# A change to a kernel

A Trainium2 kernel in Tile for eight cores. Each change is traced through the code before it is run; then its result is given, and at the end why.

## The inputs

From the reference program:

~~~python
kernel_name = 'mk_vit_tower_d1_tok_img256_r4_be659f'
~~~

The reference program's inputs, by name, type and shape, before any split over the cores:

~~~text
x: bfloat16 [16, 64, 128, 64]
L0_tok_W: bfloat16 [64, 1152]
L0_attn_Wk: bfloat16 [64, 64]
L0_attn_Wq: bfloat16 [64, 64]
L0_attn_Wv: bfloat16 [64, 64]
L0_attn_Wlr: bfloat16 [64, 1]
L0_attn_blr: bfloat16 [1]
L0_attn_Ws: bfloat16 [2, 64, 64]
L0_attn_bs: bfloat16 [2, 64]
L0_ffn_gate_w: bfloat16 [64, 16]
L0_ffn_gate_b: bfloat16 [16]
L0_ffn_w1: bfloat16 [16, 64, 128]
L0_ffn_w2: bfloat16 [16, 64, 128]
L0_ffn_w3: bfloat16 [16, 128, 64]
~~~

## The kernel

This version passes the check below.

~~~python
import math
import ml_dtypes
import numpy as np
from concourse import mybir
BF = mybir.dt.bfloat16
F16 = mybir.dt.float16
F32 = mybir.dt.float32
ACT = mybir.ActivationFunctionType
OP = mybir.AluOpType
ENG = mybir.EngineType
LR = 0.001
WD = 0.01
EPS_ADAM = 1e-8
LN_EPS = 1e-5
GSCALE = (2.0 / 64.0) * 0.1 * 0.5
NE = 16
NU = 2 * NE
NSEL = 4
def input_shard_spec():
    return {"x": (("core_a", "core_b", "hbm"), None, None, None)}
C_ID, C_CEN, C_J, C_DFT, C_TIE, C_END = 0, 128, 256, 384, 400, 416
def _consts():
    c = np.zeros((128, C_END), np.float32)
    c[:, C_ID : C_ID + 128] = np.eye(128)
    blk = np.kron(np.eye(2), np.ones((64, 64))) / 64.0
    c[:, C_CEN : C_CEN + 128] = np.eye(128) - blk
    c[:, C_J : C_J + 128] = blk
    for g in range(2):
        for f in range(9):
            for p in range(16):
                ang = 2.0 * math.pi * f * p / 16.0
                c[64 * g + f, C_DFT + p] = math.cos(ang) / 4.0
                c[64 * g + 9 + f, C_DFT + p] = -math.sin(ang) / 4.0
    c[:, C_TIE : C_TIE + 16] = -np.arange(16) * 2.0**-20
    return c.astype(np.float16)
def _sel():
    c = np.zeros((32, NSEL, 128), np.float32)
    for e in range(NSEL):
        for b in range(2):
            c[16 * b + e, e, 64 * b : 64 * b + 64] = 1.0
    return c.reshape(32, -1).astype(np.float16)
def kernel(tc, ins, outs):
    nc = tc.nc
    out = outs[0]
    x = ins["x"]
    W = ins["L0_tok_W"]
    Ws = ins["L0_attn_Ws"]
    consts_d = nc.inline_tensor(_consts(), name="consts_tab")
    sel_d = nc.inline_tensor(_sel(), name="sel_tab")
    V, S, P, T = nc.vector, nc.scalar, nc.gpsimd, nc.tensor
    H = [slice(0, 512), slice(512, 1024)]
    HALF = [slice(0, 64), slice(64, 128)]
    with (
        tc.sbuf_pool(name="const", bufs=1) as cp,
        tc.sbuf_pool(name="work", bufs=1) as wp,
        tc.sbuf_pool(name="rot", bufs=2) as rp,
        tc.manual_schedule(engines={ENG.PE, ENG.Activation, ENG.DVE, ENG.Pool}),
    ):
        def ct(shape, name, dt=BF):
            return cp.tile(shape, dt, name=name)
        wt = ct([128, 32, 64], "wt")
        cst = ct([128, C_END], "cst", F16)
        S.dma_start(out=cst[:], in_=consts_d[:, :])
        for g in range(2):
            nc.sync.dma_start(
                out=wt[64 * g : 64 * g + 18, :, :],
                in_=W[32 * g : 32 * g + 32, :].rearrange("d (r c) -> r d c", c=64),
            )
        xt = ct([128, 136, 64], "xt")
        xv = x.rearrange("b c t v -> (b c) t v")
        cuts = [0, 40, 72, 104, 128]
        for a, b in zip(cuts[:-1], cuts[1:]):
            nc.sync.dma_start(out=xt[:, a:b, :], in_=xv[:, a:b, :])
        wc = ct([128, 5, 64], "wc")
        wlr = ct([128, 1], "wlr")
        bsc = ct([128, 2], "bsc")
        blr = ct([128, 1], "blr")
        gw = ct([128, 16], "gw")
        gb = ct([128, 16], "gb")
        for b in range(2):
            S.dma_start(out=wc[HALF[b], 0, :], in_=ins["L0_attn_Wk"][:, :])
        S.preload_act_table_set("natural_log_exp_and_others")
        bdw = ct([128, 5, 128], "bdw")
        junk = ct([128, 512], "junk")
        V.memset(junk[:].bitcast(mybir.dt.uint32), 0)
        P.memset(bdw[:], 0.0)
        for b in range(2):
            P.dma_start(out=wc[HALF[b], 3:5, :], in_=Ws.rearrange("l d e -> d l e"))
        for b in range(2):
            P.dma_start(out=wlr[HALF[b], :], in_=ins["L0_attn_Wlr"][:, :])
        for b in range(2):
            P.dma_start(out=wc[HALF[b], 2, :], in_=ins["L0_attn_Wv"][:, :])
        for b in range(2):
            P.dma_start(out=wc[HALF[b], 1, :], in_=ins["L0_attn_Wq"][:, :])
        for b in range(2):
            P.dma_start(out=bsc[HALF[b], :], in_=ins["L0_attn_bs"].rearrange("l d -> d l"))
        P.dma_start(
            out=blr[:], in_=ins["L0_attn_blr"].rearrange("(a o) -> a o", a=1).to_broadcast([128, 1])
        )
        for b in range(2):
            P.dma_start(out=gw[HALF[b], :], in_=ins["L0_ffn_gate_w"][:, :])
        P.dma_start(
            out=gb[:],
            in_=ins["L0_ffn_gate_b"].rearrange("(a e) -> a e", a=1).to_broadcast([128, 16]),
        )
        w1t = ct([128, NE, 128], "w1t")
        w2t = ct([128, NE, 128], "w2t")
        w3t = ct([128, NE, 64], "w3t")
        selt = ct([32, NSEL, 128], "selt", F16)
        def late_loads():
            P.dma_start(out=selt[:], in_=sel_d[:, :].rearrange("q (e m) -> q e m", m=128))
            for t, n in ((w1t, "L0_ffn_w1"), (w2t, "L0_ffn_w2")):
                for b in range(2):
                    P.dma_start(out=t[HALF[b], :, :], in_=ins[n].rearrange("e d h -> d e h"))
            P.dma_start(out=w3t[:], in_=ins["L0_ffn_w3"].rearrange("e h o -> h e o"))
        ident = cst[:, C_ID : C_ID + 128]
        cen = cst[:, C_CEN : C_CEN + 128]
        jmat = cst[:, C_J : C_J + 128]
        epsc = ct([128, 1], "epsc", F32)
        V.memset(epsc[:], LN_EPS)
        identb = ct([128, 128], "identb")
        V.tensor_copy(out=identb[:], in_=ident)
        nj = ct([128, 128], "nj")
        V.tensor_scalar_mul(out=nj[:], in0=jmat, scalar1=-1.0)
        i2 = ct([64, 128], "i2")
        V.tensor_copy(out=i2[:, 0:64], in_=ident[0:64, 0:64])
        V.tensor_copy(out=i2[:, 64:128], in_=ident[0:64, 0:64])
        weff = ct([128, 16, 64], "weff", F16)
        WkW1 = ct([128, 128], "WkW1")
        W2T = ct([128, 128], "W2T")
        WkT = ct([128, 128], "WkT")
        h16 = wp.tile([128, 1024], F16, name="h16")
        xn = wp.tile([128, 1024], F16, name="xn")
        q16 = wp.tile([128, 1024], F16, name="q16")
        qlo = wp.tile([128, 1024], F16, name="qlo")
        xq = wp.tile([128, 1024], F16, name="xq")
        s1q = wp.tile([128, 1024], F16, name="s1q")
        s2q = wp.tile([128, 1024], F16, name="s2q")
        hcf = wp.tile([128, 1024], F32, name="hcf")
        xn2 = wp.tile([128, 1024], BF, name="xn2")
        with tc.psum_pool(name="pacc", bufs=1) as pacc:
            acc = [pacc.tile([128, 512], F32, name=f"acc{n}") for n in range(2)]
            with tc.psum_pool(name="pw", bufs=1) as pw:
                wps = pw.tile([128, 2, 512], F32, name="wps", tag="wps")
                warm = pw.tile([128, 512], F32, name="warm")
                for _ in range(9):
                    T.matmul(warm[:], lhsT=junk[:, 0:128], rhs=junk[:], start=True, stop=True)
                for d in range(32):
                    for g in range(2):
                        for b in range(2):
                            T.matmul(
                                wps[HALF[b], g, 16 * d : 16 * d + 16],
                                lhsT=wt[64 * g : 64 * g + 18, d, :],
                                rhs=cst[64 * g : 64 * g + 18, C_DFT : C_DFT + 16],
                                start=True,
                                stop=True,
                                tile_position=(64 * g, 64 * b),
                            )
                for _ in range(3):
                    T.matmul(warm[:], lhsT=junk[:, 0:128], rhs=junk[:], start=True, stop=True)
                for g in range(2):
                    src = wps[:, g, :].rearrange("q (d p) -> q d p", p=16)
                    dst = weff[:, :, 32 * g : 32 * g + 32].rearrange("q p d -> q d p")
                    if g == 0:
                        V.tensor_copy(out=dst, in_=src)
                    else:
                        S.activation(out=dst, in_=src, func=ACT.Copy)
                def stage1(q):
                    n, k = divmod(q, 2)
                    for p in range(16):
                        t0 = 32 * q + p
                        for b in range(2):
                            T.matmul(
                                acc[n][HALF[b], 256 * k : 256 * k + 256],
                                lhsT=weff[HALF[b], p, :],
                                rhs=xt[HALF[b], t0 : t0 + 25 : 8, :],
                                start=(p == 0 and k == 0),
                                stop=(p == 15),
                                tile_position=(64 * b, 64 * b),
                                skip_group_check=True,
                            )
                stage1(0)
                for b in range(2):
                    P.tensor_copy(out=bdw[HALF[b], :, HALF[b]], in_=wc[HALF[b], :, :])
                Wk, Wq, Wv, W1, W2 = (bdw[:, i, :] for i in range(5))
                wkv = ct([128, 128], "wkv", F16)
                P.tensor_sub(out=wkv[:], in0=Wk, in1=Wv)
                wlr_rep = ct([128, 128], "wlr_rep")
                P.memset(wlr_rep[:], 0.0)
                for b in range(2):
                    P.tensor_copy(
                        out=wlr_rep[HALF[b], HALF[b]], in_=wlr[HALF[b], :].to_broadcast([64, 64])
                    )
                bcol = ct([128, 2], "bcol", F32)
                P.tensor_copy(out=bcol[:], in_=bsc[:])
                hbcol = ct([128, 2], "hbcol", F32)
                P.tensor_scalar_mul(out=hbcol[:], in0=bsc[:], scalar1=0.5)
                hblr = ct([128, 1], "hblr", F32)
                P.tensor_scalar_mul(out=hblr[:], in0=blr[:], scalar1=0.5)
                late_loads()
                nbd = ct([128, 2, 128], "nbd", F16)
                P.memset(nbd[:], 0.0)
                k_tm = wp.tile([128, 8, 2, 65], BF, name="k_tm")
                x1_tm = wp.tile([128, 8, 2, 65], BF, name="x1_tm")
                P.memset(k_tm[:, :, :, 64:65], 1.0)
                P.memset(x1_tm[:, :, :, 64:65], 1.0)
                wdec = ct([128, 2, 65], "wdec", F32)
                P.tensor_scalar_mul(out=wdec[:, :, 0:64], in0=wc[:, 3:5, :], scalar1=1.0 - LR * WD)
                P.tensor_scalar_mul(out=wdec[:, :, 64], in0=bsc[:], scalar1=1.0 - LR * WD)
                bdg = ct([128, 32], "bdg", F32)
                P.memset(bdg[:], 0.0)
                for b in range(2):
                    P.tensor_copy(out=bdg[HALF[b], 16 * b : 16 * b + 16], in_=gw[HALF[b], :])
                gbias = ct([128, 16], "gbias", F32)
                P.tensor_add(out=gbias[:], in0=gb[:], in1=cst[:, C_TIE : C_TIE + 16])
                def spin(t, k):
                    for _ in range(k):
                        T.matmul(t[:], lhsT=junk[:, 0:128], rhs=junk[:], start=True, stop=True)
                def center(n):
                    S.activation(out=h16[:, H[n]], in_=acc[n][:], func=ACT.Copy)
                    if n == 1:
                        spin(warm2, 2)
                    T.matmul(
                        acc[n][:], lhsT=nj[:], rhs=h16[:, H[n]], start=False, stop=True,
                        skip_group_check=True,
                    )
                    t = rp.tile([128, 512], F16, name="sq")
                    S.activation(out=t[:], in_=acc[n][:], func=ACT.Square)
                    return t
                def rstd(pv):
                    lv = rp.tile([128, 512], F32, name="lv")
                    S.activation(out=lv[:], in_=pv[:], func=ACT.Ln, bias=epsc[:])
                    rs = rp.tile([128, 512], F32, name="rs")
                    S.activation(out=rs[:], in_=lv[:], func=ACT.Exp, scale=-0.5)
                    return rs
                stage1(1)
                stage1(2)
                V.tensor_copy(
                    out=xt[:, 128:136, :], in_=xt[:, 127:128, :].to_broadcast([128, 8, 64])
                )
                sq0 = center(0)
                pv0 = pw.tile([128, 512], F32, name="pv0")
                T.matmul(pv0[:], lhsT=jmat, rhs=sq0[:], start=True, stop=True)
                rs = rstd(pv0)
                V.tensor_mul(out=xn[:, H[0]], in0=acc[0][:], in1=rs[:])
                tp = pw.tile([128, 2, 128], BF, name="tp", tag="warm")
                T.transpose(tp[:, 0, :], Wk, identb)
                T.transpose(tp[:, 1, :], W2, identb)
                stage1(3)
                kk = pw.tile([128, 128], F32, name="kk")
                V.tensor_copy(out=WkT[:], in_=tp[:, 0, :])
                V.tensor_copy(out=W2T[:], in_=tp[:, 1, :])
                T.matmul(kk[:], lhsT=WkT[:], rhs=W1, start=True, stop=True)
                V.tensor_copy(out=WkW1[:], in_=kk[:])
                warm2 = pw.tile([128, 512], F32, name="warm2", tag="wps")
                sq1 = center(1)
                spin(warm2, 2)
                pv1 = pw.tile([128, 512], F32, name="pv1", tag="pv0")
                T.matmul(pv1[:], lhsT=jmat, rhs=sq1[:], start=True, stop=True)
                spin(warm2, 4)
                rs = rstd(pv1)
                S.preload_act_table_set("silu_and_others")
                V.tensor_mul(out=xn[:, H[1]], in0=acc[1][:], in1=rs[:])
            with tc.psum_pool(name="pp", bufs=6) as pp:
                def mm(name, dt=F32):
                    if dt == BF:
                        return pp.tile([128, 8, 128], BF, name=name, tag="mm")
                    return pp.tile([128, 512], F32, name=name, tag="mm")
                x1 = wp.tile([128, 1024], BF, name="x1")
                gg = wp.tile([128, 1024], BF, name="gg")
                da1 = wp.tile([128, 1024], BF, name="da1")
                da2 = wp.tile([128, 1024], BF, name="da2")
                da1_tm = wp.tile([128, 8, 128], BF, name="da1_tm")
                da2_tm = wp.tile([128, 8, 128], BF, name="da2_tm")
                def two(name):
                    return [rp.tile([128, 512], BF, name=name) for _ in range(2)]
                s1, s2, th, d1, d2 = map(two, ("s1", "s2", "th", "d1", "d2"))
                def f_a1(n):
                    t = mm("a1")
                    T.matmul(t[:], lhsT=WkW1[:], rhs=xn[:, H[n]], start=True, stop=True)
                    return t
                def fwd1(n):
                    a1 = f_a1(n)
                    pk = mm("pk")
                    T.matmul(pk[:], lhsT=Wk, rhs=xn[:, H[n]], start=True, stop=True)
                    S.activation(out=s1[n][:], in_=a1[:], func=ACT.Silu, bias=bcol[:, 0:1])
                    V.tensor_add(out=x1[:, H[n]], in0=pk[:], in1=s1[n][:])
                def alr(n):
                    pl = mm("pl")
                    T.matmul(pl[:], lhsT=wlr_rep[:], rhs=xn[:, H[n]], start=True, stop=True)
                    S.activation(out=th[n][:], in_=pl[:], func=ACT.Tanh, bias=hblr[:], scale=0.5)
                def fwd2(n):
                    a2 = mm("a2")
                    T.matmul(a2[:], lhsT=W2, rhs=x1[:, H[n]], start=True, stop=True)
                    S.activation(out=s2[n][:], in_=a2[:], func=ACT.Silu, bias=bcol[:, 1:2])
                    return a2
                def dsilu(out_, a_, l):
                    S.activation(
                        out=out_[:], in_=a_[:], func=ACT.Derivative_silu, bias=bcol[:, l : l + 1]
                    )
                def ktm(n):
                    kt = mm("kt")
                    for j in range(4):
                        T.matmul(
                            kt[:, 128 * j : 128 * j + 128],
                            lhsT=xn[:, 512 * n + 128 * j : 512 * n + 128 * j + 128],
                            rhs=Wk, start=True, stop=True,
                        )
                    V.tensor_copy(
                        out=k_tm[:, 4 * n : 4 * n + 4, :, 0:64],
                        in_=kt[:].rearrange("q (j b d) -> q j b d", j=4, b=2),
                    )
                def pe_tr(src, n, name):
                    t = mm(name, BF)
                    for j in range(4):
                        T.transpose(
                            t[:, j, :], src[:, 512 * n + 128 * j : 512 * n + 128 * j + 128], identb
                        )
                    return t
                pes = []
                def err_a(n):
                    pe = mm("pe")
                    pes.append(pe)
                    T.matmul(pe[:], lhsT=wkv[:], rhs=xn[:, H[n]], start=True, stop=False)
                    T.matmul(pe[:], lhsT=identb, rhs=s1[n][:], start=False, stop=False)
                def err_b(n):
                    T.matmul(pes[n][:], lhsT=identb, rhs=s2[n][:], start=False, stop=True)
                    V.scalar_tensor_tensor(
                        out=gg[:, H[n]], in0=th[n][:], scalar=1.0, in1=pes[n][:],
                        op0=OP.add, op1=OP.mult,
                    )
                def x1tm(n):
                    t = pe_tr(x1, n, "xtr")
                    V.tensor_copy(
                        out=x1_tm[:, 4 * n : 4 * n + 4, :, 0:64],
                        in_=t[:, 0:4, :].rearrange("q j (b d) -> q j b d", b=2),
                    )
                def back1(n):
                    pd = mm("pd")
                    T.matmul(pd[:], lhsT=identb, rhs=gg[:, H[n]], start=True, stop=False)
                    T.matmul(pd[:], lhsT=W2T[:], rhs=da2[:, H[n]], start=False, stop=True)
                    V.tensor_mul(out=da1[:, H[n]], in0=pd[:], in1=d1[n][:])
                mine = wp.tile([64, 2, 65], BF, name="mine")
                def grad(l, xx, dd):
                    pg = mm("pg")
                    for i in range(16):
                        j, b = divmod(i, 2)
                        T.matmul(
                            pg[0:64, 0:65], lhsT=dd[:, j, HALF[b]], rhs=xx[:, j, b, :],
                            start=(i == 0), stop=(i == 15),
                        )
                    V.tensor_copy(out=mine[:, l, :], in_=pg[0:64, 0:65])
                fwd1(0)
                fwd1(1)
                alr(0)
                err_a(0)
                a2_0 = fwd2(0)
                a2_1 = fwd2(1)
                alr(1)
                S.preload_act_table_set("derivative_silu_and_others")
                err_a(1)
                err_b(0)
                x1tm(0)
                err_b(1)
                dsilu(d2[0], a2_0, 1)
                dsilu(d2[1], a2_1, 1)
                ktm(0)
                x1tm(1)
                a1 = f_a1(0)
                dsilu(d1[0], a1, 0)
                V.tensor_mul(out=da2[:, H[0]], in0=gg[:, H[0]], in1=d2[0][:])
                ktm(1)
                a1 = f_a1(1)
                dsilu(d1[1], a1, 0)
                V.tensor_mul(out=da2[:, H[1]], in0=gg[:, H[1]], in1=d2[1][:])
                back1(0)
                back1(1)
                tt = [pe_tr(da2, 0, "tda"), pe_tr(da2, 1, "tda")]
                for n in range(2):
                    S.activation(
                        out=da2_tm[:, 4 * n : 4 * n + 4, :], in_=tt[n][:, 0:4, :], func=ACT.Copy
                    )
                tt = [pe_tr(da1, 0, "tda"), pe_tr(da1, 1, "tda")]
                for n in range(2):
                    V.tensor_copy(out=da1_tm[:, 4 * n : 4 * n + 4, :], in_=tt[n][:, 0:4, :])
                grad(1, x1_tm, da2_tm)
                grad(0, k_tm, da1_tm)
                S.preload_act_table_set("silu_and_others")
                every = wp.tile([64, 8, 130], BF, name="every")
                with tc.collective(
                    replica_groups=[list(range(8))], shared_outs=[every[:]], sems=1
                ) as cc:
                    (recv,) = cc.sems
                    inc = cc.remote_dma_broadcast_einops(
                        every[:], mine[:].rearrange("p l c -> p (l c)"), remote_sem=recv,
                        repeat="R p f -> S p R f",
                    )
                    cc.wait_inc(recv, inc, acquire=[every[:]])
                pqs = []
                for n in range(2):
                    pq = mm("pq")
                    pqs.append(pq)
                    T.matmul(pq[:], lhsT=Wq, rhs=xn[:, H[n]], start=True, stop=True)
                    S.activation(out=q16[:, H[n]], in_=pq[:], func=ACT.Copy)
                    V.tensor_sub(out=qlo[:, H[n]], in0=pq[:], in1=q16[:, H[n]])
                nb = wp.tile([128, 2], F32, name="nb")
                for l in range(2):
                    pgs = mm("pgs")
                    for r in range(8):
                        for b in range(2):
                            T.matmul(
                                pgs[HALF[b], 0:64],
                                lhsT=every[:, r, 65 * l : 65 * l + 64],
                                rhs=identb[0:64, 0:64],
                                start=(r == 0), stop=(r == 7),
                            )
                    for r in range(8):
                        T.matmul(
                            pgs[:, 64:65], lhsT=i2[:], rhs=every[:, r, 65 * l + 64 : 65 * l + 65],
                            start=(r == 0), stop=(r == 7),
                        )
                    gab = rp.tile([128, 65], F32, name="gab")
                    S.activation(out=gab[:], in_=pgs[:, 0:65], func=ACT.Abs)
                    V.tensor_scalar_add(out=gab[:], in0=gab[:], scalar1=EPS_ADAM / GSCALE)
                    V.reciprocal(out=gab[:], in_=gab[:])
                    gs = rp.tile([128, 65], F32, name="gs")
                    V.tensor_mul(out=gs[:], in0=pgs[:, 0:65], in1=gab[:])
                    for b in range(2):
                        s_ = HALF[b]
                        V.scalar_tensor_tensor(
                            out=nbd[s_, l, s_], in0=gs[s_, 0:64], scalar=-LR,
                            in1=wdec[s_, l, 0:64], op0=OP.mult, op1=OP.add,
                        )
                    V.scalar_tensor_tensor(
                        out=nb[:, l : l + 1], in0=gs[:, 64:65], scalar=-LR,
                        in1=wdec[:, l, 64:65], op0=OP.mult, op1=OP.add,
                    )
                def r1(n):
                    a1 = mm("qa1")
                    T.matmul(a1[:], lhsT=nbd[:, 0, :], rhs=q16[:, H[n]], start=True, stop=True)
                    S.activation(out=s1q[:, H[n]], in_=a1[:], func=ACT.Silu, bias=nb[:, 0:1])
                    V.tensor_add(out=xq[:, H[n]], in0=q16[:, H[n]], in1=s1q[:, H[n]])
                def r2(n):
                    a2 = mm("qa2")
                    T.matmul(a2[:], lhsT=nbd[:, 1, :], rhs=xq[:, H[n]], start=True, stop=True)
                    S.activation(out=s2q[:, H[n]], in_=a2[:], func=ACT.Silu, bias=nb[:, 1:2])
                def r3(n):
                    for t in (s1q, s2q):
                        T.matmul(
                            acc[n][:], lhsT=cen, rhs=t[:, H[n]], start=False, stop=True,
                            skip_group_check=True,
                        )
                r1(0)
                r1(1)
                r2(0)
                r2(1)
                for t in (q16, qlo):
                    for n in range(2):
                        T.matmul(
                            acc[n][:], lhsT=cen, rhs=t[:, H[n]], start=False, stop=True,
                            skip_group_check=True,
                        )
                r3(0)
                r3(1)
                sqs = []
                for n in range(2):
                    sq2 = rp.tile([128, 512], F16, name="sq")
                    sqs.append(sq2)
                    S.activation(out=sq2[:], in_=acc[n][:], func=ACT.Square)
                    V.tensor_copy(out=hcf[:, H[n]], in_=acc[n][:])
                S.preload_act_table_set("natural_log_exp_and_others")
            with tc.psum_pool(name="pm", bufs=3) as pm:
                def pair(name):
                    return pm.tile([128, 2, 512], F32, name=name, tag="pair")
                got = cp.tile([128, 2, 8, 512], BF, name="got")
                dispb = [cp.tile([128, NE, 512], BF, name=f"dispb{n}") for n in range(2)]
                h1s, h2s, sls, xss, hids = {}, {}, {}, {}, {}
                def m_sel(e):
                    db = pacc.tile([128, 512], F32, name="db", tag="acc1")
                    T.matmul(db[:], lhsT=selt[:, e, :], rhs=dT[:, H[0]], start=True, stop=True)
                    xs = rp.tile([128, 512], BF, name="xs", bufs=6)
                    V.tensor_mul(out=xs[:], in0=xn2[:, H[0]], in1=db[:])
                    xss[e] = xs
                def m_h1(u):
                    c, e = divmod(u, NE)
                    t = pair("h1")
                    for b in range(2):
                        T.matmul(
                            t[:, b, :], lhsT=w1t[HALF[b], e, :], rhs=xn2[HALF[b], H[c]],
                            start=True, stop=True,
                        )
                    sl = rp.tile([128, 2, 512], BF, name="sl", bufs=4)
                    S.activation(out=sl[:], in_=t[:], func=ACT.Silu)
                    sls[u] = sl
                def m_xs(u):
                    c, e = divmod(u, NE)
                    xs = rp.tile([128, 512], BF, name="xs", bufs=6)
                    P.tensor_mul(out=xs[:], in0=xn2[:, H[c]], in1=dispb[c][:, e, :])
                    xss[u] = xs
                def m_h2(u):
                    c, e = divmod(u, NE)
                    t = pair("h2")
                    for b in range(2):
                        T.matmul(
                            t[:, b, :], lhsT=w2t[HALF[b], e, :], rhs=xss[u][HALF[b], :],
                            start=True, stop=True,
                        )
                    hid = rp.tile([128, 2, 512], BF, name="hid", bufs=4)
                    V.tensor_mul(out=hid[:], in0=t[:], in1=sls[u][:])
                    hids[u] = hid
                def m_w3(u):
                    c, e = divmod(u, NE)
                    for b in range(2):
                        T.matmul(
                            y[c][HALF[b], :], lhsT=w3t[:, e, :], rhs=hids[u][:, b, :],
                            start=False, stop=(e == NE - 1), skip_group_check=True,
                        )
                def m_res(c):
                    for i, t in enumerate((h16, q16, s1q, s2q)):
                        T.matmul(
                            y[c][:], lhsT=ident, rhs=t[:, H[c]], start=(i == 0), stop=False,
                            skip_group_check=True,
                        )
                def finish(c):
                    yb = rp.tile([128, 512], BF, name="yb")
                    S.activation(
                        out=yb[:].rearrange("q (j jj v) -> q jj j v", j=4, jj=2),
                        in_=y[c][:].rearrange("q (jj j v) -> q jj j v", jj=2, j=4), func=ACT.Copy,
                    )
                    pz = pacc.tile([128, 4, 128], BF, name=f"pz{c}", tag=f"acc{c}")
                    for j in range(4):
                        T.transpose(pz[:, j, :], yb[:, 128 * j : 128 * j + 128], identb)
                    yt = wp.tile([128, 2, 4, 64], BF, name=f"yt{c}")
                    V.tensor_copy(
                        out=yt[:].rearrange("q b j d -> q j b d"),
                        in_=pz[:].rearrange("q j (b d) -> q j b d", b=2),
                    )
                    with tc.collective(
                        replica_groups=[list(range(8))], shared_outs=[got[:, c, :, :]], sems=1
                    ) as cc:
                        (recv,) = cc.sems
                        inc = cc.remote_dma_broadcast_einops(
                            got[:, c, :, :], yt[:].rearrange("q b j d -> q (b j d)"),
                            remote_sem=recv, repeat="R p f -> S p R f",
                        )
                        cc.wait_inc(recv, inc, acquire=[got[:, c, :, :]])
                    ov = out.rearrange("rb (v h jj j) d -> h jj v rb (j d)", v=64, h=2, jj=2)
                    for jj in range(2):
                        nc.sync.dma_start(
                            out=ov[c, jj],
                            in_=got[HALF[jj], c, :, :].rearrange("v r (b f) -> v (r b) f", b=2),
                        )
                pv = pair("pv")
                lg = pair("lg")
                for n in range(2):
                    for j in range(4):
                        k = 4 * n + j
                        T.matmul(
                            lg[:, 1, 2 * k : 2 * k + 2],
                            lhsT=sqs[n][:, 128 * j : 128 * j + 128],
                            rhs=cst[:, C_J : C_J + 128 : 64], start=True, stop=True,
                        )
                    T.matmul(pv[:, n, :], lhsT=jmat, rhs=sqs[n][:], start=True, stop=True)
                    for k in range(4 * n, 4 * n + 4):
                        T.matmul(
                            lg[:, 0, 32 * k : 32 * k + 32], lhsT=hcf[:, 128 * k : 128 * k + 128],
                            rhs=bdg[:], start=True, stop=True,
                        )
                wrm = pair("wrm")
                for i in range(8):
                    T.matmul(wrm[:, 0, :], lhsT=junk[:, 0:128], rhs=junk[:], start=True, stop=True)
                NG = 16
                def gt(name, k, dt=F32):
                    return wp.tile([128, NG, k], dt, name=name)
                lt, rt, L, top, z, ez = (
                    gt("lt", 1), gt("rt", 1), gt("L", 16), gt("top", 8), gt("z", 17), gt("ez", 17)
                )
                msk, rd, disp = gt("msk", 16), gt("rd", 1), gt("disp", 16, BF)
                S.activation(out=lt[:, :, 0], in_=lg[:, 1, 0:16], func=ACT.Ln, bias=epsc[:])
                S.activation(out=rt[:], in_=lt[:], func=ACT.Exp, scale=-0.5)
                lv2 = wp.tile([128, 2, 512], F32, name="lv2")
                rs2 = wp.tile([128, 2, 512], F32, name="rs2")
                S.activation(out=lv2[:], in_=pv[:], func=ACT.Ln, bias=epsc[:])
                S.activation(out=rs2[:], in_=lv2[:], func=ACT.Exp, scale=-0.5)
                V.tensor_tensor(
                    out=L[:], in0=lg[:, 0, 0:256].rearrange("q (g e) -> q g e", e=16),
                    in1=rt[:].to_broadcast([128, NG, 16]), op=OP.mult,
                )
                V.tensor_tensor(
                    out=L[:], in0=L[:], in1=gbias[:].unsqueeze(1).to_broadcast([128, NG, 16]),
                    op=OP.add,
                )
                for g in range(NG):
                    V.max(out=top[:, g, :], in_=L[:, g, :])
                V.tensor_tensor(
                    out=z[:, :, 0:16], in0=L[:], in1=top[:, :, 0:1].to_broadcast([128, NG, 16]),
                    op=OP.subtract,
                )
                V.tensor_sub(out=z[:, :, 16], in0=top[:, :, 1], in1=top[:, :, 0])
                S.activation(out=ez[:], in_=z[:], func=ACT.Exp)
                S.preload_act_table_set("silu_and_others")
                V.tensor_tensor(
                    out=msk[:], in0=L[:], in1=top[:, :, 1:2].to_broadcast([128, NG, 16]), op=OP.is_ge
                )
                V.tensor_mul(out=xn2[:, H[0]], in0=acc[0][:], in1=rs2[:, 0, :])
                V.tensor_scalar_add(out=rd[:], in0=ez[:, :, 16:17], scalar1=1.0)
                V.reciprocal(out=rd[:], in_=rd[:])
                V.tensor_mul(out=msk[:], in0=msk[:], in1=ez[:, :, 0:16])
                V.tensor_mul(out=disp[:], in0=msk[:], in1=rd[:].to_broadcast([128, NG, 16]))
                m_h1(0)
                m_h1(1)
                y = [pacc.tile([128, 512], F32, name="y0", tag="acc0"), None]
                m_res(0)
                pdt = pair("pdt")[:, 0, :].bitcast(BF).rearrange("q (k t) -> q k t", k=8)
                for k in range(8):
                    T.transpose(
                        pdt[0:32, k, :],
                        disp[:, 2 * k : 2 * k + 2, :].rearrange("q b e -> q (b e)"), identb,
                    )
                dT = wp.tile([32, 1024], BF, name="dT")
                V.tensor_mul(out=xn2[:, H[1]], in0=acc[1][:], in1=rs2[:, 1, :])
                V.tensor_copy(out=dT[:], in_=pdt[0:32, :, :].rearrange("q k t -> q (k t)"))
                dT_d = nc.dram_tensor("dT_scratch", [32, 1024], BF)
                nc.sync.dma_start(out=dT_d[:, :], in_=dT[:])
                for n in range(2):
                    cut = [NSEL, 8, 12, 16] if n == 0 else [0, 4, 8, 12, 16]
                    for e0, e1 in zip(cut[:-1], cut[1:]):
                        for b in range(2):
                            nc.sync.dma_start(
                                out=dispb[n][HALF[b], e0:e1, :],
                                in_=dT_d[16 * b + e0 : 16 * b + e1, H[n]]
                                .unsqueeze(0)
                                .to_broadcast([64, e1 - e0, 512]),
                            )
                m_sel(0)
                m_h2(0)
                m_sel(1)
                for u in range(NU):
                    if NSEL <= u + 4 < NU:
                        m_xs(u + 4)
                    if u + 2 < NU:
                        m_h1(u + 2)
                    if u + 2 < NSEL:
                        m_sel(u + 2)
                    if u + 1 < NU:
                        m_h2(u + 1)
                    if u == NE:
                        y[1] = pacc.tile([128, 512], F32, name="y1", tag="acc1")
                        m_res(1)
                    if u >= 1:
                        m_w3(u - 1)
                    if u - 1 == NE - 1:
                        finish(0)
                m_w3(NU - 1)
                finish(1)
~~~

## The check

Each version is built for the chip and then run in the instruction-level simulator with its race detector on. The run must end, and the outputs must be finite and agree with the reference within bounds. A version can fail by a data race, a semaphore race, a deadlock, NaN or inf, wrong values, a read of memory that it has not written, or a refusal by the build. The simulator fills memory that was never written with NaN and refuses most reads of bytes that still belong to an earlier tile. Tile gives a tile its slot at its first write; tiles of one tag take their slots in the order in which the code first writes them, while other ready work may be reordered; a deadlock over slots is found when the kernel is built. The race detector takes semaphore waits and drains, with what follows from them, as order. Queue order serves between TensorE's matmuls and transposes, except in the row-tile case below; on another engine it does not order a compute instruction's write after an earlier compute instruction's read, whatever the distance. It also counts as data races, when nothing orders them, two engines on one PSUM bank and 32-partition quadrant, reads included; two matmuls from different row tiles of one tiling mode into one bank and quadrant; and two Pool instructions in which different Q7 cores both read or both write the same 16 partitions, the cores being counted from each operand's start partition. A wait on an engine's compute instruction covers its earlier compute instructions. Most reads of SBUF or PSUM bytes last written under another tensor's name are refused, padding included.

## Change 1, to the kernel above

~~~diff
--- before.py
+++ after.py
@@ -165,20 +165,22 @@
                         V.tensor_copy(out=dst, in_=src)
                     else:
                         S.activation(out=dst, in_=src, func=ACT.Copy)
-                def stage1(q):
-                    n, k = divmod(q, 2)
+                def stage1(*qs):
                     for p in range(16):
-                        t0 = 32 * q + p
                         for b in range(2):
-                            T.matmul(
-                                acc[n][HALF[b], 256 * k : 256 * k + 256],
-                                lhsT=weff[HALF[b], p, :],
-                                rhs=xt[HALF[b], t0 : t0 + 25 : 8, :],
-                                start=(p == 0 and k == 0),
-                                stop=(p == 15),
-                                tile_position=(64 * b, 64 * b),
-                                skip_group_check=True,
-                            )
+                            for q in qs:
+                                n, k = divmod(q, 2)
+                                o = 1 - b if q == 2 else b
+                                t0 = 32 * q + p
+                                T.matmul(
+                                    acc[n][HALF[o], 256 * k : 256 * k + 256],
+                                    lhsT=weff[HALF[b], p, :],
+                                    rhs=xt[HALF[b], t0 : t0 + 25 : 8, :],
+                                    start=(p == 0 and k == 0),
+                                    stop=(p == 15),
+                                    tile_position=(64 * b, 64 * o),
+                                    skip_group_check=True,
+                                )
                 stage1(0)
                 for b in range(2):
                     P.tensor_copy(out=bdw[HALF[b], :, HALF[b]], in_=wc[HALF[b], :, :])
@@ -233,12 +235,12 @@
                     rs = rp.tile([128, 512], F32, name="rs")
                     S.activation(out=rs[:], in_=lv[:], func=ACT.Exp, scale=-0.5)
                     return rs
-                stage1(1)
-                stage1(2)
+                stage1(1, 2)
                 V.tensor_copy(
                     out=xt[:, 128:136, :], in_=xt[:, 127:128, :].to_broadcast([128, 8, 64])
                 )
                 sq0 = center(0)
+                stage1(3)
                 pv0 = pw.tile([128, 512], F32, name="pv0")
                 T.matmul(pv0[:], lhsT=jmat, rhs=sq0[:], start=True, stop=True)
                 rs = rstd(pv0)
@@ -246,7 +248,6 @@
                 tp = pw.tile([128, 2, 128], BF, name="tp", tag="warm")
                 T.transpose(tp[:, 0, :], Wk, identb)
                 T.transpose(tp[:, 1, :], W2, identb)
-                stage1(3)
                 kk = pw.tile([128, 128], F32, name="kk")
                 V.tensor_copy(out=WkT[:], in_=tp[:, 0, :])
                 V.tensor_copy(out=W2T[:], in_=tp[:, 1, :])
@@ -306,10 +307,14 @@
                             lhsT=xn[:, 512 * n + 128 * j : 512 * n + 128 * j + 128],
                             rhs=Wk, start=True, stop=True,
                         )
-                    V.tensor_copy(
-                        out=k_tm[:, 4 * n : 4 * n + 4, :, 0:64],
-                        in_=kt[:].rearrange("q (j b d) -> q j b d", j=4, b=2),
-                    )
+                    o, i = (
+                        k_tm[:, 4 * n : 4 * n + 4, :, 0:64],
+                        kt[:].rearrange("q (j b d) -> q j b d", j=4, b=2),
+                    )
+                    if n == 0:
+                        V.tensor_copy(out=o, in_=i)
+                    else:
+                        S.activation(out=o, in_=i, func=ACT.Copy)
                 def pe_tr(src, n, name):
                     t = mm(name, BF)
                     for j in range(4):
@@ -354,24 +359,24 @@
                 fwd1(1)
                 alr(0)
                 err_a(0)
+                alr(1)
                 a2_0 = fwd2(0)
                 a2_1 = fwd2(1)
-                alr(1)
                 S.preload_act_table_set("derivative_silu_and_others")
                 err_a(1)
                 err_b(0)
-                x1tm(0)
                 err_b(1)
                 dsilu(d2[0], a2_0, 1)
                 dsilu(d2[1], a2_1, 1)
+                x1tm(0)
+                x1tm(1)
                 ktm(0)
-                x1tm(1)
                 a1 = f_a1(0)
                 dsilu(d1[0], a1, 0)
                 V.tensor_mul(out=da2[:, H[0]], in0=gg[:, H[0]], in1=d2[0][:])
-                ktm(1)
                 a1 = f_a1(1)
                 dsilu(d1[1], a1, 0)
+                ktm(1)
                 V.tensor_mul(out=da2[:, H[1]], in0=gg[:, H[1]], in1=d2[1][:])
                 back1(0)
                 back1(1)
@@ -444,8 +449,8 @@
                     a2 = mm("qa2")
                     T.matmul(a2[:], lhsT=nbd[:, 1, :], rhs=xq[:, H[n]], start=True, stop=True)
                     S.activation(out=s2q[:, H[n]], in_=a2[:], func=ACT.Silu, bias=nb[:, 1:2])
-                def r3(n):
-                    for t in (s1q, s2q):
+                for t in (q16, qlo):
+                    for n in range(2):
                         T.matmul(
                             acc[n][:], lhsT=cen, rhs=t[:, H[n]], start=False, stop=True,
                             skip_group_check=True,
@@ -454,14 +459,12 @@
                 r1(1)
                 r2(0)
                 r2(1)
-                for t in (q16, qlo):
+                for t in (s1q, s2q):
                     for n in range(2):
                         T.matmul(
                             acc[n][:], lhsT=cen, rhs=t[:, H[n]], start=False, stop=True,
                             skip_group_check=True,
                         )
-                r3(0)
-                r3(1)
                 sqs = []
                 for n in range(2):
                     sq2 = rp.tile([128, 512], F16, name="sq")
@@ -506,7 +509,13 @@
                             start=True, stop=True,
                         )
                     hid = rp.tile([128, 2, 512], BF, name="hid", bufs=4)
-                    V.tensor_mul(out=hid[:], in0=t[:], in1=sls[u][:])
+                    if u % 3 == 2:
+                        hc = rp.tile([128, 512], BF, name="hc", bufs=2)
+                        S.activation(out=hc[:], in_=t[:, 1, :], func=ACT.Copy)
+                        V.tensor_mul(out=hid[:, 0, :], in0=t[:, 0, :], in1=sls[u][:, 0, :])
+                        V.tensor_mul(out=hid[:, 1, :], in0=hc[:], in1=sls[u][:, 1, :])
+                    else:
+                        V.tensor_mul(out=hid[:], in0=t[:], in1=sls[u][:])
                     hids[u] = hid
                 def m_w3(u):
                     c, e = divmod(u, NE)
@@ -531,10 +540,15 @@
                     for j in range(4):
                         T.transpose(pz[:, j, :], yb[:, 128 * j : 128 * j + 128], identb)
                     yt = wp.tile([128, 2, 4, 64], BF, name=f"yt{c}")
-                    V.tensor_copy(
-                        out=yt[:].rearrange("q b j d -> q j b d"),
-                        in_=pz[:].rearrange("q j (b d) -> q j b d", b=2),
-                    )
+                    pzv = pz[:].rearrange("q j (b d) -> q b j d", b=2)
+                    if c == 0:
+                        V.tensor_copy(out=yt[:], in_=pzv)
+                    else:
+                        V.tensor_copy(out=yt[HALF[1]], in_=pzv[HALF[1]])
+                        for b in range(2):
+                            S.activation(
+                                out=yt[HALF[0], b], in_=pzv[HALF[0], 1 - b], func=ACT.Copy
+                            )
                     with tc.collective(
                         replica_groups=[list(range(8))], shared_outs=[got[:, c, :, :]], sems=1
                     ) as cc:
@@ -567,7 +581,7 @@
                             rhs=bdg[:], start=True, stop=True,
                         )
                 wrm = pair("wrm")
-                for i in range(8):
+                for i in range(10):
                     T.matmul(wrm[:, 0, :], lhsT=junk[:, 0:128], rhs=junk[:], start=True, stop=True)
                 NG = 16
                 def gt(name, k, dt=F32):
@@ -609,8 +623,6 @@
                 V.tensor_mul(out=disp[:], in0=msk[:], in1=rd[:].to_broadcast([128, NG, 16]))
                 m_h1(0)
                 m_h1(1)
-                y = [pacc.tile([128, 512], F32, name="y0", tag="acc0"), None]
-                m_res(0)
                 pdt = pair("pdt")[:, 0, :].bitcast(BF).rearrange("q (k t) -> q k t", k=8)
                 for k in range(8):
                     T.transpose(
@@ -635,6 +647,8 @@
                 m_sel(0)
                 m_h2(0)
                 m_sel(1)
+                y = [pacc.tile([128, 512], F32, name="y0", tag="acc0"), None]
+                m_res(0)
                 for u in range(NU):
                     if NSEL <= u + 4 < NU:
                         m_xs(u + 4)
~~~

### Trace

1. The hunks, in order.
   - `stage1(*qs)`: loops p, b, q. For q == 2 the output goes to `HALF[1-b]`, with `tile_position=(64*b, 64*o)`. Banks acc0 and acc1.
   - `stage1(1, 2)` is one call, and `stage1(3)` moves up behind `center(0)`.
   - `ktm(1)` evacuates on ScalarE; tag "mm", tile `k_tm`.
   - `alr(1)`, `x1tm` and `ktm` are reordered; tag "mm", 6 slots.
   - The `q16`/`qlo` accumulation into acc moves before `r1`, and `s1q`/`s2q` follow `r2`.
   - `m_h2`: for u % 3 == 2 there is a new tile `hc`, 2 buffers, and two VectorE multiplies.
   - `finish(1)`: `yt` is filled by halves, with b exchanged on `HALF[0]`.
   - `wrm` runs 10 times; `y0` and `m_res(0)` move behind `m_sel(1)`.

2. Values of the exchanged half. For q = 2, n = 1 and k = 0, so acc1 columns 0:256 hold batch b in half 1-b, while columns 256:512 (q = 3) are straight. Is a mixed bank consistent downstream? `cen`, `nj`, `jmat`, `bdw`, `wkv`, `nbd` and `bdg` carry the same block for both halves. The gradient sums over j and b. `h16`, `q16`, `s1q`, `s2q`, `xn2` and the dispatch rows `16*b+e` all follow the same column and half. The permutation therefore survives unchanged to `y[1]`.

3. Undoing it. `finish` maps y column 256*jj + 64*j + v to yb column 128*j + 64*jj + v, so after the transpose partition 64*jj + v belongs to jj. `HALF[0]` is jj = 0, that is q = 2. There `yt[HALF[0], b]` takes `pzv[HALF[0], 1 - b]`, shape [64, 4, 64] on both sides. `HALF[1]` is q = 3, copied straight. For c = 0 nothing was exchanged. All of `yt` is written: VectorE writes partitions 64-127, ScalarE 0-63. They read different quadrants of the pz bank, and bf16 PSUM reads are legal on both engines.

4. Accumulation bits. `start` is true at p = 0 for q = 2. With b = 0 it clears acc1 on partitions 64-127, with b = 1 on 0-63. q = 3 comes later without start: its columns 256:512 have clear bits, so its first write overwrites. q = 1 finds acc0 cleared by q = 0. By the Trainium skill's PSUM page, the cleared region is the bank by the quadrants written, so no clear hits a live sum.

5. Row tiles. q = 1 and q = 2 run together: row tile 0 writes acc0 half 0 and acc1 half 1; row tile 1 writes acc0 half 1 and acc1 half 0. No bank and quadrant is shared within the call. Does q = 3 collide with q = 2? In acc1 half 0, q = 2 came from row tile 1 and q = 3 comes from row tile 0, both in the 64-by-64 mode, so an order is needed.

6. What lies between them. `center(0)` issues the ScalarE copy of acc0, then the `nj` matmul that reads `h16`. The copy waits for the last acc0 write, (p 15, b 1, q 1), and that wait covers every earlier matmul. TensorE then waits for ScalarE before `nj`. In this way all q = 2 matmuls but one are ordered before `stage1(3)`. The one left is (p 15, b 1, q 2), issued directly after the awaited instruction; it writes acc1 half 0 from rows 64-127.

7. Is that one ordered before (p 0, b 0, q 3)? Between them stands `lhsT=nj[:], rhs=h16[:, H[n]]` with K = 128, which occupies both row tiles. Queue order holds from the leftover matmul to `nj`, which shares rows 64-127, and from `nj` to q = 3, which shares rows 0-63. The tensor-engine page of the Trainium skill also states that MATMULs start and end in program order. The chain closes through the full-array matmul. The residual doubt is a detector that accepts only a semaphore for this pair, as no wait reaches that last matmul.

8. `stage1(3)` data. For p = 15 it reads xt rows 111 to 135; rows 128:136 are written by the VectorE copy, which still precedes it in code. `center(1)` still follows it.

9. Slots of "mm". New order: a1 0, pk 1, a1 2, pk 3, pl 4, pe 5, pl 6, a2 7, a2 8, pe 9, xtr 10 and 11, kt 12, a1 13 and 14, kt 15, pd 16 and 17, tda 18 to 21. Tile 11 needs pl 6, read in `alr(1)` before. Tile 13 needs at most a2 7, read by `dsilu(d2[0])` before. Tile 21 needs at most kt 15, read by the ScalarE copy, which precedes the `da2_tm` copies. Each release is earlier in code on its engine, so no cycle.

10. acc updates. The `q16`/`qlo` matmuls need only tiles written before `r1`. Addition order in each bank does not change; the Square still comes after all eight.

11. `hc`: ScalarE reads bank 1 of the pair while VectorE reads bank 0, so the banks differ. Both halves of `hid` are written. For u = 2, 5, ... up to 29, pair tile h1(u+2) needs the slot of h2(u-1), whose readers are earlier. Space grows by 2 KiB; a sum of the pools is near 192 KiB of about 208.

12. `y0`: acc0's last reader, the `xn2` multiply, is earlier; `m_res(0)` still precedes `m_w3(0)` at u = 1. `db` uses tag acc1 and is untouched.

13. Weighing: values, slots and banks close. The riskiest access is the q = 3 write to acc1 half 0 from row tile 0 after q = 2 from row tile 1, held by the K = 128 `nj` matmul and the wait before it. A pass is expected, with a data race as the main alternative.

Verdict before the run: it passes the check (chance of passing: 63 in 100).

### Result

The version failed with a data race.

~~~text
concourse.bass_interp.WorkerRaceCondition: Worker process crashed during simulation: 1 (exit code 1), 2 (exit code 1), 3 (exit code 1), 4 (exit code 1), 5 (exit code 1), 6 (exit code 1), 7 (exit code 1), 8 (exit code 1)
Worker 1 raised bass_rust.PsumBankConflict: PSUM bank conflict (core 0): PE WRITE(acc1_172) and the earlier PE WRITE(acc1_172) both use PSUM bank 1, partitions 0-31, and nothing orders them: the earlier instruction is PE instruction #472 and engine PE is only synchronized with PE instructions through #470. PSUM collision: two Tensor Engine matmuls from different row tiles (stationary operands at SBUF partitions 64 and 0, tiling mode 64x64) write the same PSUM bank quadrant (partitions 0-63 and 0-63) without ordering. The PE array runs different row tiles of one tiling mode concurrently; on trn [cut]
Prior Instruction I-450 :  PE Matmult out=[dt.float32@acc1_172_set:[[512, 64], [1, 256]]] in=[dt.bfloat16@xt_110_set+562112:[[8704, 64], [512, 4], [1, 64]], dt.float16@weff_155_set+66496:[[1024, 64], [1, 64]]] start_tensor_calc=False stop_tensor_calc=True tile_size=(64, 64) tile_position=(64, 0) ldweights=False  update:S[PE_88]++1 layer=timed_kernel
Current Instruction I-456 :  PE Matmult wait:S[DMAHW0_88]>=32 out=[dt.float32@acc1_172_set+256:[[512, 64], [1, 256]]] in=[dt.bfloat16@xt_110_set+6144:[[8704, 64], [512, 4], [1, 64]], dt.float16@weff_155_set:[[1024, 64], [1, 64]]] start_tensor_calc=False stop_tensor_calc=False tile_size=(64, 64) tile_position=(0, 0) ldweights=False  layer=timed_kernel
Prior Instruction Traceback:
File "kernel.py", line 238, in kernel
stage1(1, 2)
File "kernel.py", line 175, in stage1
T.matmul(
~~~

## Trying a fix

Step 6 names the leftover matmul and step 7 the doubt. PE #472 (I-450, xt offset 562112: p 15, b 1, q 2) lies beyond the wait through #470; I-456 is (p 0, b 0, q 3). Issuing q 2 before q 1 puts it under `center(0)`'s wait. The message is cut after "on trn".

~~~diff
--- before.py
+++ after.py
@@ -236,5 +236,5 @@
                     S.activation(out=rs[:], in_=lv[:], func=ACT.Exp, scale=-0.5)
                     return rs
-                stage1(1, 2)
+                stage1(2, 1)
                 V.tensor_copy(
                     out=xt[:, 128:136, :], in_=xt[:, 127:128, :].to_broadcast([128, 8, 64])
~~~

The last matmul of the call now writes acc0, which the copy in `center(0)` awaits, so the `nj` matmul's wait for that copy orders every q 2 write before `stage1(3)`. Within the call the two bank and half pairs stay disjoint, and both starts keep their regions. No tile, slot or byte is added. The remaining risk is a later fault that the first hid, in the exchanged half, the `hc` path or `finish(1)`; their indices and banks recount cleanly. Chance of passing: 87 in 100.

The patched version passed the check.

The run confirms that the detector finds q = 2 ordered before q = 3 once it is issued first, and that the exchanged half, the `hc` path and `finish(1)` bring no second fault in the simulator; the patched version was not run on a chip. The patch cures the fault, adds no wait and keeps the whole change. It gives up one overlap: the acc0 copy in `center(0)` now also waits for the last q = 2 matmul.

## Why change 1 failed

The check's rule decides: queue order does not serve between two row tiles of one tiling mode on one bank and quadrant, so a wait or a drain has to reach the earlier matmul. Before the change both q = 2 and q = 3 used `tile_position=(64 * b, 64 * b)`, so each half of acc1 was written in stage 1 by one row tile only.

For the chip, the PSUM page reports error 1004 or wrong sums where such writes overlap. Whether these two overlap, with the `nj` matmul between them, was not run.

The trace in hindsight. Step 7 went wrong. Steps 5 and 6 had found the pair and that the ScalarE wait stops one matmul short. Step 7 then closed it: "The chain closes through the full-array matmul." That assumed that queue order chains through a K = 128 matmul. The check as printed says queue order serves "except in the row-tile case below" and takes "semaphore waits and drains, with what follows from them, as order"; a full-array matmul is neither. It leaned on the page sentence that MATMULs end in program order and did not weigh the same skill's PSUM rule, which leaves different row tiles to software. Step 7 named this doubt itself, and step 13 ranked it below a pass.

Step 6's leftover is right, since q is the innermost loop and q = 2 came last in it; the patched version turns on just that order. Step 3's remark that VectorE and ScalarE read different quadrants of pz holds.

To carry over. When a change alters which row tile writes a PSUM bank and quadrant, or the order of such writes, list the row tile of every matmul that writes there. Where two of one tiling mode come from different row tiles, require a semaphore wait or a drain, or what follows from them, that reaches the last matmul of the earlier row tile on that bank and quadrant. A wait that stops before it does not serve, nor does a full-array matmul between them.
